# Finer PE/DVE hand-off over three PSUM z banks, block sums packed into one bank, and twelve raw quads partly staged in the accumulator tile

A Trainium2 kernel in raw Bass, reviewed for correctness before it was run.

## The reference

~~~python
import numpy as np
import jax
import jax.numpy as jnp
def _softmax(x, axis=-1):
    return jax.nn.softmax(x, axis=axis)
def _gelu(x):
    return jax.nn.gelu(x, approximate=True)
def _silu(x):
    return jax.nn.silu(x)
def _sigmoid(x):
    return jax.nn.sigmoid(x)
def _layernorm(x, axis=-1, eps=1e-05):
    m = jnp.mean(x, axis=axis, keepdims=True)
    v = jnp.var(x, axis=axis, keepdims=True)
    return (x - m) / jnp.sqrt(v + eps)
def _scatter_add(tgt, idx, src, axis=0):
    return tgt.at[idx].add(src)
def _segment_sum(src, seg, n):
    return jax.ops.segment_sum(src, seg, n)
kernel_name = 'mk_gnn_preln_d1_gnn_r8_ac0864'
def setup_inputs(seed: int=0):
    np.random.seed(seed)
    _w = jnp.asarray
    def _rec_inputs():
        import jax
        import jax.numpy as jnp
        _gk = jax.random.key(seed)
        x = -0.0005121 + 1.001 * jax.random.normal(jax.random.fold_in(_gk, 1), (12500, 64), jnp.float32)
        src = jax.random.randint(jax.random.fold_in(_gk, 2), (200000,), 0, 12500, jnp.int32)
        dst = jnp.minimum((12500 * jax.random.uniform(jax.random.fold_in(_gk, 3), (200000,)) ** 2.0).astype(jnp.int32), 99999)
        _o = jnp.argsort(dst, stable=True)
        src = src[_o]
        dst = dst[_o]
        return (x, src, dst)
    x, src, dst = _rec_inputs()
    def _L0_gnn_setup():
        import jax, jax.numpy as jnp
        import numpy as np
        N_NODES = 6250
        N_EDGES = 100000
        D_FEAT = 64
        D_HID = 128
        key = jax.random.key(seed)
        k_hid, k_w1, k_w2, k_src, k_dst = jax.random.split(key, 5)
        hid = jax.random.normal(k_hid, (N_NODES, D_FEAT), dtype=jnp.float32)
        W1 = jax.random.normal(k_w1, (2 * D_FEAT, D_HID), dtype=jnp.float32) * (1.0 / np.sqrt(2 * D_FEAT))
        b1 = jnp.zeros((D_HID,), dtype=jnp.float32)
        W2 = jax.random.normal(k_w2, (D_HID, D_FEAT), dtype=jnp.float32) * (1.0 / np.sqrt(D_HID))
        b2 = jnp.zeros((D_FEAT,), dtype=jnp.float32)
        src_idx = jax.random.randint(k_src, (N_EDGES,), 0, N_NODES, dtype=jnp.int64 if jax.config.jax_enable_x64 else jnp.int32)
        dst_idx = jax.random.randint(k_dst, (N_EDGES,), 0, N_NODES, dtype=jnp.int64 if jax.config.jax_enable_x64 else jnp.int32)
        return {'hid': hid, 'W1': W1, 'b1': b1, 'W2': W2, 'b2': b2, 'src_idx': src_idx, 'dst_idx': dst_idx}
    _L0_gnn_all = _L0_gnn_setup()
    _L0_gnn_in = {k: v for k, v in _L0_gnn_all.items() if k in ('W1', 'b1', 'W2', 'b2')}
    del _L0_gnn_all
    return {'x': x, 'src': src, 'dst': dst, 'L0_gnn_W1': _L0_gnn_in['W1'], 'L0_gnn_b1': _L0_gnn_in['b1'], 'L0_gnn_W2': _L0_gnn_in['W2'], 'L0_gnn_b2': _L0_gnn_in['b2']}
def reference(x, src, dst, L0_gnn_W1, L0_gnn_b1, L0_gnn_W2, L0_gnn_b2):
    import jax
    import jax.numpy as jnp
    def _L0_gnn_ref(hid, W1, b1, W2, b2, src_idx, dst_idx):
        import jax, jax.numpy as jnp
        import numpy as np
        N_NODES = 6250
        N_EDGES = 100000
        D_FEAT = 64
        D_HID = 128
        n_nodes = hid.shape[0]
        e = jnp.concatenate([hid[src_idx], hid[dst_idx]], axis=1)
        m = jax.nn.relu(e @ W1 + b1) @ W2 + b2
        s = jax.ops.segment_sum(m, dst_idx, num_segments=n_nodes)
        cnt = jax.ops.segment_sum(jnp.ones((m.shape[0],), dtype=m.dtype), dst_idx, num_segments=n_nodes)
        return s / jnp.maximum(cnt, 1.0)[:, None]
    h = jnp.maximum(_layernorm(x, axis=-1), 0.0)
    x = x + _L0_gnn_ref(h, L0_gnn_W1, L0_gnn_b1, L0_gnn_W2, L0_gnn_b2, src, dst)
    return x
_drawn_inputs = setup_inputs
def setup_inputs(seed=0):
    import zlib
    import numpy as np
    out = dict(_drawn_inputs(seed))
    spreads = {'L0_gnn_b1': (0.0, 0.1), 'L0_gnn_b2': (0.0, 0.1)}
    factors = {}
    for name, (base, spread) in spreads.items():
        noise = np.random.default_rng([zlib.crc32(name.encode()), seed]).standard_normal(out[name].shape)
        drawn = base * np.exp(spread * noise) if base else spread * noise
        out[name] = jnp.asarray(drawn.astype(out[name].dtype))
    for name, factor in factors.items():
        out[name] = (out[name] * factor).astype(out[name].dtype)
    return out
~~~

## The kernel before

This version passed the check below.

Parts that the change does not touch are left out, as marked.

~~~python
import math
from contextlib import ExitStack
import concourse.bass as bass
from concourse import mybir
F32 = mybir.dt.float32
BF16 = mybir.dt.bfloat16
I32 = mybir.dt.int32
ALU = mybir.AluOpType
U16 = mybir.dt.uint16
ACT = mybir.ActivationFunctionType
AX = mybir.AxisListType
NODES, FEAT, HID, EDGES = 12500, 64, 128, 200000
EPS = 1e-5
NP = 125
NT = NODES // NP
PAIRS = NT // 2
SPLIT = 112
UNIT = 4
UNITS = -(-PAIRS // UNIT)
LOADS = (0, 1, 3, 6, 9, UNITS)
STAGES, HS = 4, 2
WIN = 128
QE = 512
QUADS = -(-EDGES // QE)
FULL = EDGES // QE
REST = EDGES - FULL * QE
CHUNKS = -(-EDGES // 128)
QT = -(-QUADS // 128)
RAW, RAW_A = 10, 6
SLOTS, RING = 36, 26
AHEAD_LEAST, AHEAD_STEP = 8, 48
WINDOWS = 8
COUNTS = 16
Q0 = 26
COUPLES = -(-(QUADS - Q0) // 2)
GROUP_SIZES = ((126, 4), (320, 2), (QT * 128, 1))
def groups():
    first, sizes = Q0, []
# ... lines 39 to 43 left out
GROUPS = groups()
GROUP = [None] * Q0 + [i for i, quads in enumerate(GROUPS) for _ in quads]
def couple(m):
    return range(Q0 + 2 * m, min(Q0 + 2 * m + 2, QUADS))
def couple_of(n):
    return (n - Q0) // 2
BLOCKS = []
# ... lines 51 to 55 left out
BLOCK = [k for m in range(COUPLES) for k, groups_k in enumerate(BLOCKS) if GROUP[Q0 + 2 * m] in groups_k]
BLOCK_END = [couple_of(GROUPS[groups_k[-1]][-1]) for groups_k in BLOCKS]
PARTS = [sorted({GROUP[n] for n in couple(m)}) for m in range(COUPLES)]
def parts_to(m):
    return sum(len(p) for p in PARTS[:m])
def groups_to(k):
    return sum(len(p) for p in BLOCKS[:k])
FAR = 255.0
PAD = 65535
MOST = NODES // WIN + 2
ACOLS = 12800
BT = 4
BATCHES = NT // BT
LATE = 4
RISE = NODES / (EDGES / QE) ** 2
# ... lines 71 to 77 left out
MEAN_BLOCK = [min(BLOCK[couple_of(last_quad(b))] + 1, len(BLOCKS) - 1) for b in range(BATCHES)]
BEFORE, AFTER = 0.75, 1.75
# ... lines 80 to 82 left out
DENSE = max(near(n)[-1] for n in range(Q0)) + 1
NC = 4 * Q0
HIGH_DIGITS = -(-NODES // 512)
PER_GROUP = 125 // HIGH_DIGITS
DGROUPS = -(-DENSE // PER_GROUP)
TALLIES = [(i, 4 * n + c) for i in range(DGROUPS) for n in range(Q0) for c in range(4)
           if near(n)[0] < PER_GROUP * (i + 1) and near(n)[-1] >= PER_GROUP * i]
TALLY_FIRST = [min(p for p, (i, _) in enumerate(TALLIES) if i == k) for k in range(DGROUPS)]
TALLY_LAST = [max(p for p, (i, _) in enumerate(TALLIES) if i == k) for k in range(DGROUPS)]
ROUND_TALLIES, TALLY_ROUND, TALLY_PLACES = 5, 3, 10
# ... lines 93 to 97 left out
SPAN = 1024
SPANS = -(-NODES // SPAN)
TAIL = NODES - SPAN * (SPANS - 1)
BUFFERS = 6
PRODUCT_ROUND = tally_round(len(TALLIES) - 1) + 7
SPAN_ROUNDS = [10] * (SPANS - 1) + [5]
SPAN_FIRST = [PRODUCT_ROUND + sum(SPAN_ROUNDS[:k]) for k in range(SPANS)]
PRODUCT_LAST = PRODUCT_ROUND + sum(SPAN_ROUNDS) - 1
SPREAD_FROM = PRODUCT_ROUND
MEMBER_FROM = PRODUCT_ROUND
# ... lines 108 to 115 left out
MEAN_AT_OF = [BLOCK_END[k] + 2 for k in MEAN_BLOCK]
# ... lines 117 to 120 left out
ORDER = sorted(range(BATCHES), key=lambda b: MEAN_AT_OF[b])
MEAN_AT = [MEAN_AT_OF[b] for b in ORDER]
assert len(set(MEAN_AT)) == BATCHES
STORED = (0, 4, 8, 12, 16, 20, 23, 24, BATCHES)
STORES = sorted((1 + max(ORDER.index(b) for b in range(first, to)), first, to) for first, to in zip(STORED, STORED[1:]))
def gnn_kernel(nc, x, src, dst, W1, b1, W2, b2, out):
    p_table = nc.dram_tensor("p_table", [NODES, HID], F32).ap()
    q_table = nc.dram_tensor("q_table", [NODES + WIN, HID], F32).ap()
    rel_table = nc.dram_tensor("rel_table", [QT * 128, QE], BF16).ap()
    tally_table = nc.dram_tensor("tally_table", [DGROUPS * PER_GROUP * HIGH_DIGITS, 512], U16).ap()
    ctx = ExitStack()
    with ctx:
        def sb(name, shape, dt=F32):
            return ctx.enter_context(nc.sbuf_tensor(name, shape, dt))
        def sem(name):
            return ctx.enter_context(nc.semaphore(name))
# ... lines 137 to 161 left out
        NE = QT * QE
        ZERO_DVE, ZERO_ACT = (2 * NE, 2 * NE + 3800), (2 * NE + 3800, 2 * NE + 6600)
# ... lines 164 to 179 left out
        idx_raw = sb("idx_raw", [128, 4 * RAW], I32)
        src_e = sb("src_e", [128, QT * 512], I32)
        rel_e = sb("rel_e", [128, QT * 512])
        rel_q = sb("rel_q", [128, QT, QE], BF16)
        rows_of = [rel_q[:, :, :].rearrange("p t e -> p (t e)"), rows_b[:, :]]
        g = sb("g", [128, SLOTS, 4 * HID])
        slots = g[:, :, :].rearrange("p k c -> p (k c)")
        P_AT, UNIT_COLS = RAW * 512, 2 * UNIT * HID
        HT_AT = SLOTS * 512 - PAIRS * NP
        RAW_AT = HT_AT - 4 * RAW * FEAT
        HT_SLOT, RAW_SLOT = HT_AT // 512, RAW_AT // 512
        p_stage = [slots[0:NP, P_AT + k * UNIT_COLS:P_AT + (k + 1) * UNIT_COLS] for k in range(STAGES)]
        ht = slots[:, HT_AT:HT_AT + PAIRS * NP].rearrange("p (b n) -> p b n", n=NP)
        raw_h = slots[:, RAW_AT:RAW_AT + 4 * RAW * FEAT].rearrange("p (j f) -> p j f", f=FEAT)
        def above_ring(at, words, dt):
            at += RING * 512
            return slots[:, at:at + words].bitcast(dt)
        low_digits = slots[:, RING * 512:RING * 512 + 512]
        low_hot = [above_ring(512 + 256 * k, 256, BF16) for k in range(TALLY_PLACES)]
        high_hot = [above_ring(3072 + 64 * k, 64, BF16)[:, 0:125] for k in range(TALLY_PLACES)]
        tally_stage = above_ring(3712, 256, U16)[0:125, :]
        q_dense = above_ring(3712, 128, F32)[0:DENSE, :]
        tally_row = [above_ring(512 * k, 512, U16) for k in range(BUFFERS)]
# ... lines 203 to 215 left out
        w1_flat = w1[:, :, :, :].rearrange("p a b h -> p (a b h)")
        qw = [(work if k < 4 else w1_flat)[:, HID * (k % 4):HID * (k % 4 + 1)] for k in range(WINDOWS)]
        member = work[:, 512:2560].rearrange("p (k c w) -> p k c w", k=2, c=8)
        spreads = [work[:, 2560 + 1024 * k:2560 + 1024 * (k + 1)] for k in range(2)]
        windows_of = member[0:1, 1, 0:4, :].rearrange("o c w -> o (c w)").bitcast(I32)
        z_all = [ctx.enter_context(nc.psum_tensor(f"z{i}", [128, 1024], F32)) for i in range(2)]
        single = [ctx.enter_context(nc.psum_tensor(f"bank{i}", [128, 512], F32))[:, :] for i in (2, 3, 6, 7)]
        halves = [z[:, 512 * k:512 * (k + 1)] for z in z_all for k in range(2)]
        bank = halves[0:2] + single[0:2] + halves[2:4] + single[2:4]
        u_bank, turn_bank = bank[2:4], bank[4]
        o = bank[7][0:NP, WIN:WIN + BT * (FEAT + 1)].rearrange("p (t f) -> p t f", t=BT)
        o_last = bank[5][0:NP, WIN:WIN + BT * (FEAT + 1)].rearrange("p (t f) -> p t f", t=BT)
        v_bank = bank[6][0:FEAT + 1, 0:2 * WIN]
        v_last = bank[4][0:FEAT + 1, 0:2 * WIN]
        columns_p = bank[7][:, 0:WIN]
        z, turned = z_all
        tally_bank = [turned[:, 512 * k:512 * (k + 1)] for k in range(2)]
        h_bank, rows_bank = bank[0:2], (bank[2:4], bank[4:6])
        idents, consts, pads, w1_zero, eps_there, zeroed, fold_done = sems(
            "idents consts pads w1_zero eps_there zeroed fold_done")
        w_in, b1_in, w2_in, b2_in, idx_in, src_in, dst_in, q_pad = sems(
            "w_in b1_in w2_in b2_in idx_in src_in dst_in q_pad")
        x_in = [sem(f"x_in{n}") for n in range(len(LOADS) - 1)]
        stats_done, two_done, diff_done, var_done, sq_done, m2_done, std_done, rstd_done, shift_done = sems(
            "stats_done two_done diff_done var_done sq_done m2_done std_done rstd_done shift_done")
        h_done, ht_psum, ht_done, p_psum, q_psum, p_staged, q_staged = sems(
# ... lines 242 to 282 left out
        def edges_of(table, t):
            if t == 0:
                return table[:, t, :].rearrange("q (e c) -> q c e", c=4)
            return table[:, t, :].rearrange("q (c e) -> q c e", c=4)
        def chunks_of(n):
            return CHUNKS - 4 * n if n == QUADS - 1 else 4
        def unit_pairs(u):
            return min(UNIT, PAIRS - UNIT * u)
        def banks_of(u):
            return -(-unit_pairs(u) // 2)
        def banks_to(u):
            return sum(banks_of(k) for k in range(u))
        def all_out(k):
            return 32 * len(range(k, UNITS, STAGES))
        def slot(n):
            return (n - Q0) % RING
        def o_of(i):
            return o_last if i == BATCHES - 1 else o
        def v_of(k):
            return v_last if k == len(BLOCKS) - 1 else v_bank
        def fars_to(m):
            return max(m - SPREAD_FROM, 0) + max(m - MEMBER_FROM, 0)
        def chunks_in(m):
            return sum(chunks_of(n) for n in couple(m))
        def rows_of_p(m):
            k = slot(Q0 + 2 * m)
            return g[:, k:k + 2, :].rearrange("p k c -> p (k c)")[:, 0:HID * chunks_in(m)]
        def rows_landed(m):
            rounds, k = divmod(m, RING // 2)
            return 128 * (rounds - (2 * k < RAW)) + 16 * chunks_in(m)
        def first_nodes(eng, n):
            _, nodes = nc.values_load_multi_w_load_instructions(
# ... lines 315 to 327 left out
        def first_rows_in(eng):
            eng.wait_ge(raw_p_done, RAW)
            for k in range(RAW // 2, RING // 2):
                eng.wait_ge(gathered[k], 128)
        def items(eng, per_quad, per_window, after=None):
            count_items = eng.alloc_register("items")
            eng.reg_mov(count_items, 1)
# ... lines 335 to 346 left out
        def _(sp):
            def load_edges(what, to, loaded):
# ... lines 349 to 352 left out
                sp.dma_start(to[0:rows, QT - 1, :],
                             what[at:at + rows * QE].rearrange("(p e) -> p e", e=QE)).then_inc(loaded, 16)
                sp.dma_start(to[rows:rows + 1, QT - 1, 0:REST],
                             what[FULL * QE:EDGES].rearrange("(p e) -> p e", p=1)).then_inc(loaded, 16)
            sp.dma_start(idx_raw[:, :].rearrange("p (n c) -> p n c", c=4),
                         src[Q0 * QE:(Q0 + RAW) * QE].rearrange("(n p c) -> p n c", p=128, c=4)).then_inc(idx_in, 16)
            for n, (u, to) in enumerate(zip(LOADS, LOADS[1:])):
                b = slice(UNIT * u, min(UNIT * to, PAIRS))
# ... lines 361 to 365 left out
            def store_units(table, stage, staged, stored):
                for u in range(UNITS):
                    b = slice(UNIT * u, UNIT * u + unit_pairs(u))
                    rows = stage[u % STAGES].rearrange("p (b h) -> p b h", h=2 * HID)[:, 0:unit_pairs(u), :]
                    sp.wait_ge(staged, banks_to(u + 1))
                    sp.dma_start(table[0:SPLIT, b, :], rows[0:SPLIT]).then_inc(stored[u % STAGES], 16)
                    sp.dma_start(table[SPLIT:NP, b, :], rows[SPLIT:NP]).then_inc(stored[u % STAGES], 16)
            store_units(p_v, p_stage, p_staged, p_out)
            sp.wait_ge(pads, 2)
# ... lines 375 to 384 left out
            def store_means(k):
                means_done, b, to = STORES[k]
                tiles, s = pairs(xs[:, BT * b:BT * to, :]), slice(BT * b // 2, BT * to // 2)
                sp.wait_ge(mean_done, means_done)
                sp.dma_start(out_v[0:SPLIT, s, :], tiles[0:SPLIT]).then_inc(out_done, 16)
                sp.dma_start(out_v[SPLIT:NP, s, :], tiles[SPLIT:NP]).then_inc(out_done, 16)
            def load_window(i, first):
                k = i % WINDOWS
                if i >= WINDOWS:
                    sp.wait_ge(zq_done, couple_of(GROUPS[i - WINDOWS][-1]) + 1)
                sp.dma_start(qw[k], q_table[bass.ds(first, WIN), :]).then_inc(window_in[k], 16)
            def load_rows(j):
                if j >= 2:
                    sp.wait_ge(spread_done, parts_to(2 * (j - 1)))
                sp.dma_start(rows_of[j % 2], rel_table[Q0 + 4 * j:Q0 + 4 * j + 4, :]
                             .rearrange("(o q) e -> o (q e)", o=1)
                             .to_broadcast([128, 4 * QE])).then_inc(rows_there[j % 2], 16)
            def store_tallies(i):
                sp.wait_ge(tally_staged, i + 1)
# ... lines 404 to 456 left out
            def general():
                def load_general(n, j, m):
                    low_n = sp.value_load(base_i[0:1, bass.ds(n, 1)], min_val=0, max_val=NODES - 1)
                    at = window_start(sp, low_n, j)
                    sp.wait_ge(item_done, m)
                    sp.dma_start(qw[0], q_table[bass.ds(at, WIN), :]).then_inc(w_loaded, 16)
                items(sp, None, load_general)
                for k in range(len(STORES)):
                    store_means(k)
            if_one_window(sp, fast, general)
            sp.wait_ge(out_done, 32 * len(STORES))
        @block.gpsimd
        def _(pool):
            nc.gpsimd.memset(ident[:, :], 0.0).then_inc(idents, 1)
            pool.wait_ge(idents, 1)
            nc.gpsimd.affine_select(out=ident[:, :], in_=ident[:, :], compare_op=ALU.not_equal, fill=1.0,
                                    base=0, pattern=[[-1, 128]], channel_multiplier=1).then_inc(idents, 1)
            nc.gpsimd.iota(columns[:, :], pattern=[[1, WIN]], base=0, channel_multiplier=0,
                           allow_small_or_imprecise_dtypes=True).then_inc(consts, 1)
            nc.gpsimd.iota(rows_f[:, :], pattern=[[0, 1]], base=0, channel_multiplier=1,
                           allow_small_or_imprecise_dtypes=True).then_inc(consts, 1)
            nc.gpsimd.iota(shift[:, :], pattern=[[WIN, MOST]], base=0, channel_multiplier=0,
                           allow_small_or_imprecise_dtypes=True).then_inc(consts, 1)
            pool.wait_ge(idx_in, 16)
            for n in range(RAW):
                for j in range(4 * n, 4 * n + 4):
                    nc.gpsimd.indirect_dma_start(
                        out=raw_h[:, j, :], out_offset=None, in_=x,
                        in_offset=bass.IndirectOffsetOnAxis(ap=idx_raw[:, j:j + 1], axis=0)).then_inc(raw_in[n >= RAW_A], 16)
            for k in range(STAGES):
                pool.wait_ge(p_out[k], all_out(k))
            def gather(n):
                r = n - Q0
                if r == RAW or n % 128 == 0:
                    pool.wait_ge(src_table, n // 128 + 1)
                if r == RAW_SLOT:
                    pool.wait_ge(raw_psum, RAW // 2)
                if r == HT_SLOT:
                    pool.wait_ge(q_psum, UNITS)
                if r >= RING and (r - RING) % 4 == 0:
                    ahead = max(AHEAD_LEAST, RING - 4 * ((r - RING) // AHEAD_STEP))
                    pool.wait_ge(u_psum, (r - ahead) // 2 + 2)
                for j in range(chunks_of(n)):
                    nc.gpsimd.indirect_dma_start(
                        out=g[:, slot(n), j * HID:(j + 1) * HID], out_offset=None, in_=p_table,
                        in_offset=bass.IndirectOffsetOnAxis(ap=src_e[:, 4 * n + j:4 * n + j + 1], axis=0))\
                        .then_inc(gathered[slot(n) // 2], 16)
            def fast():
                for n in range(Q0 + RING, QUADS):
                    gather(n)
            def general():
                first_rows_in(pool)
                pool.wait_ge(src_table, QT)
                for n in range(QUADS):
                    pool.wait_ge(rows_used, n + 1)
                    for j in range(4):
                        nc.gpsimd.indirect_dma_start(
# ... lines 514 to 520 left out
        def _(act):
            nc.scalar.preload_act_table(ACT.Sqrt)
            act.wait_ge(w1_zero, 1)
            for half in (0, 1):
                act.dma_start(w1[FEAT * half:FEAT * (half + 1), half, :, :],
                              W1.rearrange("(a f) h -> f a h", a=2)).then_inc(w_in, 16)
            act.dma_start(b1_all[:, :], b1.rearrange("(o h) -> o h", o=1).to_broadcast([NP, HID])).then_inc(b1_in, 16)
            act.dma_start(w2[:, :], W2).then_inc(w2_in, 16)
            act.wait_ge(fold_done, 1)
            act.dma_start(fold[FEAT:FEAT + 1, 0:FEAT], b2.rearrange("(o f) -> o f", o=1)).then_inc(b2_in, 16)
            act.wait_ge(zeroed, 1)
            def no_sums(at, to):
# ... lines 533 to 535 left out
            act.wait_ge(eps_there, 1)
            def root_of(n, rows, to):
                act.wait_ge(m2_done, n + 1)
                nc.scalar.activation(to, to, ACT.Sqrt, bias=eps[0:rows, :], scale=1.0 / FEAT).then_inc(std_done, 1)
# ... lines 540 to 573 left out
            def raw_p_of(n):
                act.wait_ge(raw_p_psum, n + 1)
                nc.scalar.copy(g[:, n, :], bank[6 + n % 2][:, :]).then_inc(raw_p_done, 1)
            root_of(len(LOADS) - 1, 128, r_var[:, 0:4 * RAW_A])
            for r in range(RAW // 2):
# ... lines 579 to 604 left out
                act.wait_ge(u_psum, m - 1)
                for c in range(chunks_in(m)):
                    last = nc.scalar.activation(member[:, m % 2, c, :], columns[:, :], ACT.Abs,
                                                bias=rel_e[:, NC + 8 * m + c:NC + 8 * m + c + 1], scale=-1.0)
                last.then_inc(far_done, 1)
                act.wait_ge(far_done, fars_to(m + 1))
                to = member[:, m % 2, 0:chunks_in(m), :]
                nc.scalar.activation(to, to, ACT.Relu, bias=1.0, scale=-1.0)
            def relu(m):
                act.wait_ge(z_done, m + 1)
                nc.scalar.activation(rows_of_p(m), rows_of_p(m), ACT.Relu).then_inc(r_done, 1)
            def copy_sums(k):
                w = WIN * len(BLOCKS[k])
                act.wait_ge(u_psum, BLOCK_END[k] + 1)
                nc.scalar.copy(sums_u[:, k % 2, 0:w], u_bank[k % 2][:, 0:w]).then_inc(u_copied, 1)
            def far_low_of(p):
                if p >= TALLY_PLACES:
                    act.wait_ge(tallied, p - TALLY_PLACES + 1)
                j = TALLIES[p][1]
# ... lines 624 to 673 left out
        def _(dve):
# ... lines 675 to 682 left out
            def squares_of(n, st, a_two, a_diff, a_var):
# ... lines 684 to 690 left out
                dve.wait_ge(sq_done, n + 1)
                nc.vector.tensor_tensor(a_var, a_var, a_diff, ALU.add).then_inc(m2_done, 1)
            def scales_of(n, a_two, a_std, a_rstd, a_shift):
                dve.wait_ge(std_done, n + 1)
# ... lines 695 to 725 left out
                normalise(u)
                if u + 1 in LOADS[1:-1]:
                    load_scales(LOADS.index(u + 1))
                if u == 6:
                    dve.wait_ge(src_in, 48)
                    nc.vector.tensor_copy(src_f[:, 0, :], src_i[:, 0, :]).then_inc(src_cast, 1)
            def raw_scales(n, at, to):
                dve.wait_ge(raw_in[at > 0], 64 * (to - at))
                for j in range(4 * at, 4 * to):
                    last = nc.vector.bn_stats(raw_stats[:, j, :], raw_h[:, j, :])
                last.then_inc(stats_done, 1)
                s = slice(4 * at, 4 * to)
                squares_of(n, raw_stats[:, s, :], r_two[:, s], r_diff[:, s], r_var[:, s])
                scales_of(n, r_two[:, s], r_var[:, s], r_rstd[:, s], r_shift[:, s])
                rows = raw_h[:, s, :]
                nc.vector.tensor_tensor(rows, rows, r_rstd[:, s].unsqueeze(2).to_broadcast([128, 4 * (to - at), FEAT]),
                                        ALU.mult).then_inc(raw_scaled, 1)
                dve.wait_ge(raw_scaled, 1 + (at > 0))
                dve.wait_ge(shift_done, n + 1)
                nc.vector.tensor_tensor(rows, rows, r_shift[:, s].unsqueeze(2).to_broadcast([128, 4 * (to - at), FEAT]),
                                        ALU.add).then_inc(raw_h_done, 1)
            def q_of(u):
                dve.wait_ge(q_psum, u + 1)
                if u >= STAGES:
                    dve.wait_ge(q_out[u % STAGES], 32 * (u // STAGES))
                for m in range(banks_of(u)):
                    nc.vector.tensor_tensor(q_stage[u % STAGES][:, 512 * m:512 * (m + 1)]
                                            .rearrange("p (t h) -> p t h", h=HID),
                                            rows_bank[(UNITS + u) % 2][m][0:NP, :].rearrange("p (t h) -> p t h", h=HID),
                                            b1_all[:, :].unsqueeze(1).to_broadcast([NP, 4, HID]),
                                            ALU.add).then_inc(q_staged, 1)
            raw_scales(len(LOADS) - 1, 0, RAW_A)
            nc.vector.tensor_copy(src_f[:, 1:QT, :], src_i[:, 1:QT, :]).then_inc(src_cast, 1)
# ... lines 759 to 765 left out
            dve.wait_ge(dst_cast, 1)
            nc.vector.tensor_reduce(low[:, :], dst_f[:, :, :], AX.X, ALU.min).then_inc(low_done, 1)
            nc.vector.tensor_reduce(high[:, 0:QT - 1], dst_f[:, 0:QT - 1, :], AX.X, ALU.max).then_inc(high_done, 1)
            nc.vector.scalar_tensor_tensor(real[:, :], dst_f[:, QT - 1, :], float(PAD), dst_f[:, QT - 1, :],
# ... lines 770 to 773 left out
            for t in range(QT):
                nc.vector.tensor_scalar(limit[:, t:t + 1], rows_f[:, :], float(128 * t - LATE), 0.0,
                                        ALU.add, ALU.max).then_inc(limit_done, 1)
            dve.wait_ge(limit_done, QT)
            nc.vector.scalar_tensor_tensor(limit[:, :], limit[:, :], RISE, limit[:, :],
# ... lines 779 to 815 left out
            dve.wait_ge(dense_range, 5)
            nc.vector.tensor_tensor(above, edge, high[0:Q0, 0:1], ALU.is_lt).then_inc(dense_range, 1)
            dve.wait_ge(dense_range, 6)
            nc.vector.tensor_tensor(below, below, above, ALU.add).then_inc(dense_range, 1)
            dve.wait_ge(dense_range, 7)
            nc.vector.scalar_tensor_tensor(worst[0:Q0, 0:1], below, float(WIN), worst[0:Q0, 0:1],
                                           ALU.mult, ALU.add).then_inc(worst_done, 1)
            for t in range(QT):
                nc.vector.tensor_scalar(rel_q[:, t, :].rearrange("q (c e) -> q c e", c=4), edges_of(dst_f, t),
                                        low_group[:, t:t + 1], FAR, ALU.subtract, ALU.min).then_inc(row_table, 1)
            dve.wait_ge(span_psum, 2)
            nc.vector.tensor_copy(worst_i[:, :], bank[2][0:1, :]).then_inc(worst_done_i, 1)
            dve.wait_ge(worst_done_i, 1)
            nc.vector.tensor_reduce(widest[:, :], worst_i[:, 0:QUADS], AX.X, ALU.max).then_inc(widest_done, 1)
            nc.vector.tensor_copy(spans_i[:, :], bank[1][0:1, :]).then_inc(span_done_i, 1)
            nc.vector.tensor_copy(base_i[:, :], base[0:1, :]).then_inc(windows, 1)
            for t in range(QT):
# ... lines 833 to 840 left out
            def spread_of(m):
                dve.wait_ge(rows_there[m // 2 % 2], 16 * (m // 4 + 1))
                at = 0
                for k, i in enumerate(PARTS[m]):
# ... lines 845 to 847 left out
                    nc.vector.tensor_scalar(spreads[m % 2][:, at:at + w], rows_of[m // 2 % 2][:, row:row + w], rows_f[:, :],
                                            0.0, ALU.is_equal, ALU.add, accum_out=count[:, j:j + 1]).then_inc(spread_done, 1)
                    at += w
            def members_of(m):
                if m >= 2:
                    dve.wait_ge(u_psum, m - 1)
                nc.vector.tensor_tensor(member[:, m % 2, :, :],
                                        columns_p.unsqueeze(1).to_broadcast([128, 8, WIN]),
                                        rel_e[:, NC + 8 * m:NC + 8 * m + 8].unsqueeze(2).to_broadcast([128, 8, WIN]),
                                        ALU.is_equal)
            def add_rows(m):
                dve.wait_ge(zq_done, m + 1)
                if 2 * m < RAW:
                    dve.wait_ge(raw_p_done, 2 * m + 2)
                else:
                    dve.wait_ge(gathered[slot(Q0 + 2 * m) // 2], rows_landed(m))
                nc.vector.tensor_tensor(rows_of_p(m), z[:, 0:HID * chunks_in(m)], rows_of_p(m), ALU.add)\
                    .then_inc(z_done, 1)
            def add_sums(k, firsts):
                dve.wait_ge(v_psum, k + 1)
                for j, i in enumerate(BLOCKS[k]):
                    if j:
                        dve.wait_ge(v_done, groups_to(k) + j)
                    v = sums[:, bass.ds(firsts[(GROUPS[i][0] - Q0) % 8], WIN)]
                    nc.vector.tensor_tensor(v, v, v_of(k)[:, WIN * j:WIN * (j + 1)], ALU.add).then_inc(v_done, 1)
            def means(i):
                b, k = ORDER[i], i % 2
                dve.wait_ge(o_psum, i + 1)
                if i >= 2:
                    dve.wait_ge(mean_done, i - 1)
                nc.vector.tensor_scalar(most[:, k, :], o_of(i)[:, :, FEAT], 1.0, None, ALU.max).then_inc(most_done, 1)
                dve.wait_ge(most_done, i + 1)
                nc.vector.reciprocal(inverse[:, k, :], most[:, k, :]).then_inc(inverse_done, 1)
# ... lines 881 to 1002 left out
        def _(pe):
# ... lines 1004 to 1036 left out
            def products_q(u):
                pe.wait_ge(p_staged, banks_to(min(UNITS, UNITS - 1 + u)))
                if u >= 2:
                    pe.wait_ge(q_staged, banks_to(u - 1))
                products(u, 1, q_psum, rows_bank[(UNITS + u) % 2])
            def turn_raw(r):
                pe.wait_ge(raw_h_done, 1 + (2 * r >= RAW_A))
                if r < 2:
                    pe.wait_ge(ht_done, UNITS)
                else:
                    pe.wait_ge(raw_turned, r - 1)
                for k in range(4):
                    j = 8 * r + 2 * k
                    last = nc.tensor.transpose(h_bank[r % 2][:, 128 * k:128 * (k + 1)],
                                               raw_h[:, j:j + 2, :].rearrange("p j f -> p (j f)"), ident[:, :])
                last.then_inc(raw_psum, 1)
            def products_raw(n):
                pe.wait_ge(raw_turned, n // 2 + 1)
                if n < 2:
                    pe.wait_ge(src_table, 1)
                else:
                    pe.wait_ge(raw_p_done, n - 1)
                for k in range(2):
                    last = nc.tensor.matmul(bank[6 + n % 2][:, 256 * k:256 * (k + 1)], raw_t[:, n // 2 % 2, 2 * (n % 2) + k, :],
# ... lines 1061 to 1070 left out
            pe.wait_ge(src_cast, 2)
            pe.wait_ge(raw_p_done, RAW)
            for t in range(1, QT):
                if t >= 3:
                    pe.wait_ge(src_table, t - 1)
                turn_edges(src_f, t, bank[6 + t % 2], src_psum)
            pe.wait_ge(low_done, 1)
            pe.wait_ge(raw_turned, RAW // 2)
            for t in range(QT):
                last = nc.tensor.matmul(bank[0][:, 128 * t:128 * (t + 1)], low[:, t:t + 1].to_broadcast([128, 128]),
# ... lines 1081 to 1090 left out
            pe.wait_ge(dst_cast, 1)
            pe.wait_ge(base_done, 1 + len(GROUP_SIZES))
            turn_edges(dst_f, 0, bank[0], dst_psum)
            pe.wait_ge(span_done_i, 1)
            turn_edges(dst_f, 1, bank[1], dst_psum)
            for t in range(2, QT):
                pe.wait_ge(dst_table, t - 1)
                turn_edges(dst_f, t, bank[t % 2], dst_psum)
            pe.wait_ge(w2_in, 16)
            pe.wait_ge(b2_in, 16)
            pe.wait_ge(dst_table, QT)
            pe.wait_ge(src_table, QT)
            pe.wait_ge(worst_done_i, 1)
            def spread_q(m):
                pe.wait_ge(spread_done, parts_to(m + 1))
                if m:
                    pe.wait_ge(z_done, m)
                for n in couple(m):
                    i = GROUP[n]
                    if n == GROUPS[i][0]:
                        pe.wait_ge(window_in[i % WINDOWS], 16 * (i // WINDOWS + 1))
                    for c in range(chunks_of(n)):
                        at = 512 * (n % 2) + 128 * c
                        last = nc.tensor.matmul(z[:, at:at + HID], spreads[m % 2][:, at:at + 128],
                                                qw[i % WINDOWS], start=True, stop=True)
                last.then_inc(zq_done, 1)
            def sum_edges(m):
                pe.wait_ge(r_done, m + 1)
                k = BLOCK[m]
                for n in couple(m):
                    i = GROUP[n]
                    at = WIN * BLOCKS[k].index(i)
                    for c in range(chunks_of(n)):
                        last = nc.tensor.matmul(u_bank[k % 2][:, at:at + WIN], g[:, slot(n), HID * c:HID * (c + 1)],
# ... lines 1125 to 1127 left out
            def turn_counts(v, parts, at):
                for j in parts:
                    nc.tensor.matmul(v[FEAT:FEAT + 1, at:at + WIN], count[:, j % COUNTS:j % COUNTS + 1], ident[:, :],
                                     start=j == parts[0], stop=j == parts[-1])
            def times_w2(k):
                if k and k < len(BLOCKS) - 1:
                    pe.wait_ge(v_done, groups_to(k))
                for j, i in enumerate(BLOCKS[k]):
                    parts = [parts_to(m) + p for m in range(COUPLES) for p, of in enumerate(PARTS[m]) if of == i]
# ... lines 1137 to 1139 left out
                nc.tensor.matmul(v_of(k)[0:FEAT, 0:w], w2[:, :], sums_u[:, k % 2, 0:w],
                                 start=True, stop=True).then_inc(v_psum, 1)
            def turn_sums(i):
                b = ORDER[i]
                if 0 < i < BATCHES - 1:
# ... lines 1145 to 1166 left out
            def turn_p(k):
                pe.wait_ge(p_rows_in, 16 * (k + 1) if k < SPANS - 1 else 16 * (k + 2))
                if k:
                    pe.wait_ge(product_done, DENSE * k)
# ... lines 1171 to 1176 left out
            def dense(m):
                if m == TALLY_ROUND - 1:
                    pe.wait_ge(q_dense_in, 16)
                    nc.tensor.transpose(tally_bank[1][:, 0:DENSE], q_dense, ident[0:DENSE, 0:DENSE]).then_inc(q_dense_psum, 1)
                for p in tallies(m - 1):
                    tally(p)
# ... lines 1183 to 1193 left out
                if m == PRODUCT_LAST + 1:
                    pe.wait_ge(added_done, 3)
                    for i in range(DGROUPS):
                        at, to = PER_GROUP * i, min(PER_GROUP * (i + 1), DENSE)
                        nc.tensor.matmul(tally_bank[1][FEAT:FEAT + 1, at:to], edges_d[:, i:i + 1], of_node[:, 0:to - at],
                                         start=True, stop=True)
                    nc.tensor.matmul(tally_bank[1][0:FEAT, 0:DENSE], w2[:, :], by_count, start=True, stop=True)\
                        .then_inc(v_dense_psum, 1)
            def fast():
                spread_q(0)
                for m in range(COUPLES + 3):
                    if m - 1 in (COUPLES - 2, COUPLES - 1):
                        sum_edges(m - 1)
                    if 2 <= m < COUPLES + 2 and m - 2 == BLOCK_END[BLOCK[m - 2]]:
                        times_w2(BLOCK[m - 2])
                    if 1 <= m < COUPLES - 1:
                        sum_edges(m - 1)
                    if m + 1 < COUPLES:
                        spread_q(m + 1)
                    dense(m)
                    for i in range(BATCHES):
                        if MEAN_AT[i] == m:
                            pe.wait_ge(v_done, groups_to(MEAN_BLOCK[ORDER[i]] + 1))
                            if ORDER[i] == 0:
                                pe.wait_ge(dense_added, 1)
                            turn_sums(i)
            def general():
                def window_general(n, j, m):
                    loads = pe.to_reg(m * 16)
                    pe.wait_ge(m_made, m)
                    for c in range(4):
                        last = nc.tensor.transpose(turn_bank[:, 128 * c:128 * (c + 1)], member[:, 0, c, :], ident[:, :])
                    last.then_inc(m_turned, 1)
                    pe.wait_ge(m_spread, m)
                    pe.wait_ge(w_loaded, loads)
# ... lines 1229 to 1240 left out
                    nc.tensor.matmul(v_bank[0:FEAT, 0:WIN], w2[:, :], sums_u[:, 0, 0:WIN],
                                     start=True, stop=True).then_inc(v_made, 1)
                items(pe, None, window_general)
                pe.wait_ge(all_added, 1)
# ... lines 1245 to 1247 left out
_INS = ["x", "src", "dst", "L0_gnn_W1", "L0_gnn_b1", "L0_gnn_W2", "L0_gnn_b2"]
def kernel(**inputs):
# ... lines 1250 to 1255 left out
    for name in _INS:
        a = _np.ascontiguousarray(inputs[name])
        arrays[f"in_{name}_dram"] = a
        args.append(nc.dram_tensor(f"in_{name}_dram", a.shape, _mybir.dt.from_np(a.dtype), kind="ExternalInput").ap())
    out = nc.dram_tensor("out_0_dram", [NODES, FEAT], F32, kind="ExternalOutput").ap()
# ... lines 1261 to 1264 left out
~~~

## The change

The edge loop should stall less between the tensor and vector engines. The spread products now rotate by quad over three PSUM banks (0, 1 and 3), with `zq_done` and `z_done` counted per quad. To free the third bank, both block accumulators move into the halves of bank 2, and the tensor engine's loop is reordered so one spread goes ahead of `sum_edges`. `RAW` grows from 10 to 12, with the later raw rows staged in a part of `acc` that is not yet in use, and the end of the loop is unrolled to shorten the tail.

~~~diff
--- before.py
+++ after.py
@@ -25,9 +25,9 @@
 FULL = EDGES // QE
 REST = EDGES - FULL * QE
 CHUNKS = -(-EDGES // 128)
 QT = -(-QUADS // 128)
-RAW, RAW_A = 10, 6
+RAW, RAW_A = 12, 6
 SLOTS, RING = 36, 26
 AHEAD_LEAST, AHEAD_STEP = 8, 48
 WINDOWS = 8
 COUNTS = 16
@@ -185,13 +185,16 @@
         g = sb("g", [128, SLOTS, 4 * HID])
         slots = g[:, :, :].rearrange("p k c -> p (k c)")
         P_AT, UNIT_COLS = RAW * 512, 2 * UNIT * HID
         HT_AT = SLOTS * 512 - PAIRS * NP
-        RAW_AT = HT_AT - 4 * RAW * FEAT
+        RAW_AT = HT_AT - 4 * RAW_A * FEAT
         HT_SLOT, RAW_SLOT = HT_AT // 512, RAW_AT // 512
         p_stage = [slots[0:NP, P_AT + k * UNIT_COLS:P_AT + (k + 1) * UNIT_COLS] for k in range(STAGES)]
         ht = slots[:, HT_AT:HT_AT + PAIRS * NP].rearrange("p (b n) -> p b n", n=NP)
-        raw_h = slots[:, RAW_AT:RAW_AT + 4 * RAW * FEAT].rearrange("p (j f) -> p j f", f=FEAT)
+        raw_parts = [rows.rearrange("p (j f) -> p j f", f=FEAT) for rows in (
+            slots[:, RAW_AT:RAW_AT + 4 * RAW_A * FEAT],
+            acc[:, ZERO_ACT[1]:ZERO_ACT[1] + 4 * (RAW - RAW_A) * FEAT])]
+        assert ZERO_ACT[1] + 4 * (RAW - RAW_A) * FEAT <= ACOLS and P_AT + STAGES * UNIT_COLS <= RAW_AT and RAW_A % 2 == 0
         def above_ring(at, words, dt):
             at += RING * 512
             return slots[:, at:at + words].bitcast(dt)
         low_digits = slots[:, RING * 512:RING * 512 + 512]
@@ -221,15 +224,16 @@
         z_all = [ctx.enter_context(nc.psum_tensor(f"z{i}", [128, 1024], F32)) for i in range(2)]
         single = [ctx.enter_context(nc.psum_tensor(f"bank{i}", [128, 512], F32))[:, :] for i in (2, 3, 6, 7)]
         halves = [z[:, 512 * k:512 * (k + 1)] for z in z_all for k in range(2)]
         bank = halves[0:2] + single[0:2] + halves[2:4] + single[2:4]
-        u_bank, turn_bank = bank[2:4], bank[4]
+        u_bank, turn_bank = [bank[2][:, 2 * WIN * k:2 * WIN * (k + 1)] for k in range(2)], bank[4]
         o = bank[7][0:NP, WIN:WIN + BT * (FEAT + 1)].rearrange("p (t f) -> p t f", t=BT)
         o_last = bank[5][0:NP, WIN:WIN + BT * (FEAT + 1)].rearrange("p (t f) -> p t f", t=BT)
         v_bank = bank[6][0:FEAT + 1, 0:2 * WIN]
         v_last = bank[4][0:FEAT + 1, 0:2 * WIN]
         columns_p = bank[7][:, 0:WIN]
         z, turned = z_all
+        z_of = [bank[0], bank[1], bank[3]]
         tally_bank = [turned[:, 512 * k:512 * (k + 1)] for k in range(2)]
         h_bank, rows_bank = bank[0:2], (bank[2:4], bank[4:6])
         idents, consts, pads, w1_zero, eps_there, zeroed, fold_done = sems(
             "idents consts pads w1_zero eps_there zeroed fold_done")
@@ -293,16 +297,24 @@
         def banks_to(u):
             return sum(banks_of(k) for k in range(u))
         def all_out(k):
             return 32 * len(range(k, UNITS, STAGES))
+        def raw_h(j, k=1):
+            part = j >= 4 * RAW_A
+            at = j - 4 * RAW_A * part
+            return raw_parts[part][:, at:at + k, :]
         def slot(n):
             return (n - Q0) % RING
         def o_of(i):
             return o_last if i == BATCHES - 1 else o
         def v_of(k):
             return v_last if k == len(BLOCKS) - 1 else v_bank
         def fars_to(m):
             return max(m - SPREAD_FROM, 0) + max(m - MEMBER_FROM, 0)
+        def z_quad(n):
+            return z_of[(n - Q0) % len(z_of)][:, 0:HID * chunks_of(n)]
+        def quads_to(m):
+            return min(2 * m, QUADS - Q0)
         def chunks_in(m):
             return sum(chunks_of(n) for n in couple(m))
         def rows_of_p(m):
             k = slot(Q0 + 2 * m)
@@ -390,9 +402,9 @@
                 sp.dma_start(out_v[SPLIT:NP, s, :], tiles[SPLIT:NP]).then_inc(out_done, 16)
             def load_window(i, first):
                 k = i % WINDOWS
                 if i >= WINDOWS:
-                    sp.wait_ge(zq_done, couple_of(GROUPS[i - WINDOWS][-1]) + 1)
+                    sp.wait_ge(zq_done, GROUPS[i - WINDOWS][-1] - Q0 + 1)
                 sp.dma_start(qw[k], q_table[bass.ds(first, WIN), :]).then_inc(window_in[k], 16)
             def load_rows(j):
                 if j >= 2:
                     sp.wait_ge(spread_done, parts_to(2 * (j - 1)))
@@ -480,18 +492,18 @@
             pool.wait_ge(idx_in, 16)
             for n in range(RAW):
                 for j in range(4 * n, 4 * n + 4):
                     nc.gpsimd.indirect_dma_start(
-                        out=raw_h[:, j, :], out_offset=None, in_=x,
+                        out=raw_h(j)[:, 0, :], out_offset=None, in_=x,
                         in_offset=bass.IndirectOffsetOnAxis(ap=idx_raw[:, j:j + 1], axis=0)).then_inc(raw_in[n >= RAW_A], 16)
             for k in range(STAGES):
                 pool.wait_ge(p_out[k], all_out(k))
             def gather(n):
                 r = n - Q0
                 if r == RAW or n % 128 == 0:
                     pool.wait_ge(src_table, n // 128 + 1)
                 if r == RAW_SLOT:
-                    pool.wait_ge(raw_psum, RAW // 2)
+                    pool.wait_ge(raw_psum, RAW_A // 2)
                 if r == HT_SLOT:
                     pool.wait_ge(q_psum, UNITS)
                 if r >= RING and (r - RING) % 4 == 0:
                     ahead = max(AHEAD_LEAST, RING - 4 * ((r - RING) // AHEAD_STEP))
@@ -610,9 +622,9 @@
                 act.wait_ge(far_done, fars_to(m + 1))
                 to = member[:, m % 2, 0:chunks_in(m), :]
                 nc.scalar.activation(to, to, ACT.Relu, bias=1.0, scale=-1.0)
             def relu(m):
-                act.wait_ge(z_done, m + 1)
+                act.wait_ge(z_done, quads_to(m + 1))
                 nc.scalar.activation(rows_of_p(m), rows_of_p(m), ACT.Relu).then_inc(r_done, 1)
             def copy_sums(k):
                 w = WIN * len(BLOCKS[k])
                 act.wait_ge(u_psum, BLOCK_END[k] + 1)
@@ -731,14 +743,14 @@
                     nc.vector.tensor_copy(src_f[:, 0, :], src_i[:, 0, :]).then_inc(src_cast, 1)
             def raw_scales(n, at, to):
                 dve.wait_ge(raw_in[at > 0], 64 * (to - at))
                 for j in range(4 * at, 4 * to):
-                    last = nc.vector.bn_stats(raw_stats[:, j, :], raw_h[:, j, :])
+                    last = nc.vector.bn_stats(raw_stats[:, j, :], raw_h(j)[:, 0, :])
                 last.then_inc(stats_done, 1)
                 s = slice(4 * at, 4 * to)
                 squares_of(n, raw_stats[:, s, :], r_two[:, s], r_diff[:, s], r_var[:, s])
                 scales_of(n, r_two[:, s], r_var[:, s], r_rstd[:, s], r_shift[:, s])
-                rows = raw_h[:, s, :]
+                rows = raw_h(4 * at, 4 * (to - at))
                 nc.vector.tensor_tensor(rows, rows, r_rstd[:, s].unsqueeze(2).to_broadcast([128, 4 * (to - at), FEAT]),
                                         ALU.mult).then_inc(raw_scaled, 1)
                 dve.wait_ge(raw_scaled, 1 + (at > 0))
                 dve.wait_ge(shift_done, n + 1)
@@ -855,19 +867,20 @@
                                         columns_p.unsqueeze(1).to_broadcast([128, 8, WIN]),
                                         rel_e[:, NC + 8 * m:NC + 8 * m + 8].unsqueeze(2).to_broadcast([128, 8, WIN]),
                                         ALU.is_equal)
             def add_rows(m):
-                dve.wait_ge(zq_done, m + 1)
-                if 2 * m < RAW:
-                    dve.wait_ge(raw_p_done, 2 * m + 2)
-                else:
-                    dve.wait_ge(gathered[slot(Q0 + 2 * m) // 2], rows_landed(m))
-                nc.vector.tensor_tensor(rows_of_p(m), z[:, 0:HID * chunks_in(m)], rows_of_p(m), ALU.add)\
-                    .then_inc(z_done, 1)
+                for n in couple(m):
+                    dve.wait_ge(zq_done, n - Q0 + 1)
+                    if 2 * m < RAW:
+                        dve.wait_ge(raw_p_done, n - Q0 + 1)
+                    elif n == couple(m)[0]:
+                        dve.wait_ge(gathered[slot(n) // 2], rows_landed(m))
+                    rows = g[:, slot(n), 0:HID * chunks_of(n)]
+                    nc.vector.tensor_tensor(rows, z_quad(n), rows, ALU.add).then_inc(z_done, 1)
             def add_sums(k, firsts):
                 dve.wait_ge(v_psum, k + 1)
                 for j, i in enumerate(BLOCKS[k]):
-                    if j:
+                    if j or k == len(BLOCKS) - 1:
                         dve.wait_ge(v_done, groups_to(k) + j)
                     v = sums[:, bass.ds(firsts[(GROUPS[i][0] - Q0) % 8], WIN)]
                     nc.vector.tensor_tensor(v, v, v_of(k)[:, WIN * j:WIN * (j + 1)], ALU.add).then_inc(v_done, 1)
             def means(i):
@@ -1047,9 +1060,9 @@
                     pe.wait_ge(raw_turned, r - 1)
                 for k in range(4):
                     j = 8 * r + 2 * k
                     last = nc.tensor.transpose(h_bank[r % 2][:, 128 * k:128 * (k + 1)],
-                                               raw_h[:, j:j + 2, :].rearrange("p j f -> p (j f)"), ident[:, :])
+                                               raw_h(j, 2).rearrange("p j f -> p (j f)"), ident[:, :])
                 last.then_inc(raw_psum, 1)
             def products_raw(n):
                 pe.wait_ge(raw_turned, n // 2 + 1)
                 if n < 2:
@@ -1100,20 +1113,19 @@
             pe.wait_ge(b2_in, 16)
             pe.wait_ge(dst_table, QT)
             pe.wait_ge(src_table, QT)
             pe.wait_ge(worst_done_i, 1)
-            def spread_q(m):
+            def spread_q(n):
+                m, i = couple_of(n), GROUP[n]
                 pe.wait_ge(spread_done, parts_to(m + 1))
-                if m:
-                    pe.wait_ge(z_done, m)
-                for n in couple(m):
-                    i = GROUP[n]
-                    if n == GROUPS[i][0]:
-                        pe.wait_ge(window_in[i % WINDOWS], 16 * (i // WINDOWS + 1))
-                    for c in range(chunks_of(n)):
-                        at = 512 * (n % 2) + 128 * c
-                        last = nc.tensor.matmul(z[:, at:at + HID], spreads[m % 2][:, at:at + 128],
-                                                qw[i % WINDOWS], start=True, stop=True)
+                if n - Q0 >= len(z_of):
+                    pe.wait_ge(z_done, n - Q0 + 1 - len(z_of))
+                if n == GROUPS[i][0]:
+                    pe.wait_ge(window_in[i % WINDOWS], 16 * (i // WINDOWS + 1))
+                for c in range(chunks_of(n)):
+                    at = 512 * (n % 2) + 128 * c
+                    last = nc.tensor.matmul(z_quad(n)[:, 128 * c:128 * c + HID], spreads[m % 2][:, at:at + 128],
+                                            qw[i % WINDOWS], start=True, stop=True)
                 last.then_inc(zq_done, 1)
             def sum_edges(m):
                 pe.wait_ge(r_done, m + 1)
                 k = BLOCK[m]
@@ -1199,25 +1211,36 @@
                                          start=True, stop=True)
                     nc.tensor.matmul(tally_bank[1][0:FEAT, 0:DENSE], w2[:, :], by_count, start=True, stop=True)\
                         .then_inc(v_dense_psum, 1)
             def fast():
-                spread_q(0)
-                for m in range(COUPLES + 3):
-                    if m - 1 in (COUPLES - 2, COUPLES - 1):
-                        sum_edges(m - 1)
-                    if 2 <= m < COUPLES + 2 and m - 2 == BLOCK_END[BLOCK[m - 2]]:
+                def turn_batch(i):
+                    pe.wait_ge(v_done, groups_to(MEAN_BLOCK[ORDER[i]] + 1))
+                    if ORDER[i] == 0:
+                        pe.wait_ge(dense_added, 1)
+                    turn_sums(i)
+                for n in couple(0):
+                    spread_q(n)
+                for m in range(COUPLES):
+                    if m >= 2 and m - 2 == BLOCK_END[BLOCK[m - 2]]:
                         times_w2(BLOCK[m - 2])
-                    if 1 <= m < COUPLES - 1:
+                    if m + 1 < COUPLES:
+                        spread_q(couple(m + 1)[0])
+                    if m:
                         sum_edges(m - 1)
                     if m + 1 < COUPLES:
-                        spread_q(m + 1)
+                        for n in couple(m + 1)[1:]:
+                            spread_q(n)
                     dense(m)
                     for i in range(BATCHES):
                         if MEAN_AT[i] == m:
-                            pe.wait_ge(v_done, groups_to(MEAN_BLOCK[ORDER[i]] + 1))
-                            if ORDER[i] == 0:
-                                pe.wait_ge(dense_added, 1)
-                            turn_sums(i)
+                            turn_batch(i)
+                sum_edges(COUPLES - 1)
+                assert BLOCK_END[-2:] == [COUPLES - 2, COUPLES - 1]
+                for k in (len(BLOCKS) - 2, len(BLOCKS) - 1):
+                    times_w2(k)
+                for i in range(BATCHES):
+                    if MEAN_AT[i] >= COUPLES:
+                        turn_batch(i)
             def general():
                 def window_general(n, j, m):
                     loads = pe.to_reg(m * 16)
                     pe.wait_ge(m_made, m)
~~~

## The check

The check is the build for the chip, then a run in the instruction-level simulator with its race detector on. The run must end, and the outputs must be finite and agree with the reference within bounds. The ways it can end:

A. it passes
B. a data race: two accesses to the same memory (SBUF, PSUM or DRAM) that nothing orders, a PSUM bank conflict among them
C. a semaphore race: a wait that different increments can meet, or an increment or clear that is not ordered with a wait and can change what the wait sees
D. deadlock or hang: instructions wait on each other for ever, whether the build finds the cycle, the simulator stops, or the run times out
E. NaN or inf turns up in an output or on the way
F. wrong values: finite, but they differ from the reference by more than the check allows
G. a read of memory that was never written or still holds another tile's data, or an access out of bounds
H. the build refuses the kernel: no space, an operand or instruction that the hardware rules do not allow, or a check of the builder such as low-precision accumulation
I. the chip stops the program with an error

## The review, before the run

Basic numbers: QUADS = 391, Q0 = 26 and COUPLES = 183. The last couple (m = 182) holds only quad 390, with three chunks.

**Raw rows.**
- `P_AT` = 6144, so the stages end at 10240. `RAW_AT` = 12182 − 1536 = 10646, so the new assert holds. `RAW_SLOT` = 20.
- `pe.wait_ge`-style guarding on the pool side, `pool.wait_ge(raw_psum, RAW_A // 2)`, covers j = 0..23, which is exactly the part left in `slots`.
- The second part is `acc[:, 10696:12232]`, inside 12800.
- `raw_in` counts are 64·6 for each part. `turn_raw(3)` is the first to need `raw_h_done` 2, and no transpose pair straddles the parts.
- The clearing of `acc` beyond `ZERO_ACT[1]` is not shown. It must come after the transposes, which leaves some residual risk.

**z rotation.**
- Quad q uses bank 0, 1 or 3. `pe.wait_ge(z_done, n - Q0 + 1 - len(z_of))` means quad q−3 has been read before its bank is rewritten.
- `add_rows` waits for `zq_done` per quad. `relu` waits for `quads_to(m + 1)`, capped at 365. `load_window` is converted to quad units.
- Setup reads of bank 3 by DVE precede `spread_of` in DVE order, and PE waits for `spread_done`. `p_staged` covers the earlier P evacuation. Safe.
- A weak wait remains possible only if a line not shown still counts couples.

**Deadlock.**
- The first spread of couple m+1 now precedes `sum_edges(m-1)`. It needs `z_done` ≥ 2m, which `sum_edges(m-1)` needs through `relu` anyway, and it needs `spread_of(m+1)`.
- This is safe unless that spread is queued behind a wait on `u_psum` ≥ m. The gather's run-ahead closes no cycle.

**v and sums at the tail.**
- Both `times_w2` calls now precede the late batches. The last uses `v_last` in bank 4, and `add_sums` gained the missing `v_done` wait. Safe.

**u accumulators: the place that deserves the least trust.**
- Before, `u_bank = bank[2:4]` gave consecutive blocks separate banks. Now both are halves of `bank[2]`.
- Accumulation stays right. A later group's start clears only written-bits, and the earlier block is already finished.
- Bank exclusion is different. The PSUM page of the Trainium skill says a PE write and a ScalarE read in one bank and quadrant collide even at disjoint columns, so halves give no protection.
- `copy_sums(k)` on ACT reads half k%2 after `u_psum` reaches `BLOCK_END[k] + 1`. The next block's `sum_edges` writes the other half.
- `sum_edges` shows only one wait, `pe.wait_ge(r_done, m + 1)`. Inside the loop, protection comes from `times_w2(BLOCK[m - 2])` standing before `sum_edges(m - 1)`. It consumes `sums_u`, so it must wait for that copy.
- The unrolled tail breaks this order. At m = 182 PE runs `sum_edges(181)`. It then runs `sum_edges(COUPLES - 1)`, and only afterwards `times_w2` for the last two blocks.
- The new assert says those blocks end at 181 and 182. So couple 182 starts a new block in the other half of bank 2, exactly when ACT is released to copy the block of couple 181.
- Only `r_done` ≥ 183 could order the two. Quad 390's spread is issued at m = 181, so `relu(182)` can finish before `sum_edges(181)` does.
- The order is safe only if ACT issues `copy_sums` of block 181 before `relu(182)`. That would serialise relu, sum and copy on every one-couple block.
- The old code put the last two `sum_edges` calls ahead of `times_w2`. That suggests relu runs ahead of the copy. It was harmless then because the banks differed.
- PE's three matmuls into bank 2 and ACT's copy out of bank 2 are therefore probably unordered.

**Rest.** Each DVE add takes one PSUM operand, shapes match for the three-chunk quad, and numerics are unchanged. SBUF grows by only a few hundred bytes.

Chances: A 31%, B 50%, C 2%, D 7%, E 1%, F 4%, G 2%, H 2%, I 1%.

Forecast: B

## The result

The version failed with a data race.

~~~text
PsumBankConflict: PSUM bank conflict (core 0): Activation READ(bank2) and the earlier PE WRITE(bank2) both use PSUM bank 4, partitions 0-31, and nothing orders them: the earlier instruction is PE instruction #3959 and engine Activation is only synchronized with PE instructions through #3956. Two engines may not access one 2048-byte PSUM bank within the same 32-partition quadrant at the same time, reads included and whether or not their bytes overlap (here partitions 0-127 on PE and 0-127 on Activation): the bank is one single-ported RAM per partition and the hardware does not arbitrate. On trn2 the NEFF runs to completion and NRT reports TRAINIUM_NC_ERROR_TYPE_PSUM_COLLISION (NRT_EXEC_COMPLETED_WITH_ERR, code 1004), a colliding read can return corrupted data and a colliding Activation or DVE write is mostly dropped; measured for every pairing of a PE write, an Activation read or write and a DVE read or write in one block, clean across quadrants and across banks. Order the two with a semaphore wait, or put them on different banks. (neuron-cc's scheduler fences such pairs, in a pass concourse does not run; Tile serializes the accesses to each PSUM bank.)
Prior Instruction I-30338 :  PE Matmult out=[dt.float32@bank2_set+256:[[512, 128], [1, 128]]] in=[dt.float32@work_set+768:[[4608, 128], [1, 128]], dt.float32@g_set+256:[[18432, 128], [1, 128]]] start_tensor_calc=False stop_tensor_calc=True tile_size=(128, 128) tile_position=(0, 0)  update:S[u_psum]++1
Current Instruction I-17273 : ACT TensorCopy wait:S[u_psum]>=182 out=[dt.float32@sums_u_set:[[512, 128], [1, 256]]] in=[dt.float32@bank2_set:[[512, 128], [1, 256]]]  update:S[u_copied]++1
~~~

## The repair

A later version passed the same check. Against the failing version:

~~~diff
--- before.py
+++ after.py
@@ -1123,18 +1123,20 @@
                     pe.wait_ge(window_in[i % WINDOWS], 16 * (i // WINDOWS + 1))
                 for c in range(chunks_of(n)):
                     at = 512 * (n % 2) + 128 * c
                     last = nc.tensor.matmul(z_quad(n)[:, 128 * c:128 * c + HID], spreads[m % 2][:, at:at + 128],
                                             qw[i % WINDOWS], start=True, stop=True)
                 last.then_inc(zq_done, 1)
             def sum_edges(m):
                 pe.wait_ge(r_done, m + 1)
                 k = BLOCK[m]
+                if k and (m == 0 or BLOCK[m - 1] < k):
+                    pe.wait_ge(u_copied, k)
                 for n in couple(m):
                     i = GROUP[n]
                     at = WIN * BLOCKS[k].index(i)
                     for c in range(chunks_of(n)):
                         last = nc.tensor.matmul(u_bank[k % 2][:, at:at + WIN], g[:, slot(n), HID * c:HID * (c + 1)],
                                                 member[:, m % 2, 4 * (n % 2) + c, :], start=n == GROUPS[i][0] and c == 0,
                                                 stop=n == GROUPS[i][-1] and c == chunks_of(n) - 1)
                 last.then_inc(u_psum, 1)
             def turn_counts(v, parts, at):
~~~

## Why

**The fault.** The change puts both block accumulators into one PSUM bank:

`u_bank, turn_bank = [bank[2][:, 2 * WIN * k:2 * WIN * (k + 1)] for k in range(2)], bank[4]`

Before, `u_bank` was `bank[2:4]`, so consecutive blocks used different banks. ACT could copy one block out while PE summed the next, and no wait was needed between the two.

**Which instructions met.** The PE instruction can be counted out from its operands.
- `work_set+768` is 256 into `member`. That is buffer 0, chunk place 2, so the couple and the quad are even and c = 2.
- `g_set+256` is slot 0, chunk 2.
- It carries `stop_tensor_calc=True` at c = 2, so the quad has three chunks. Only quad 390 has three, since 1563 − 4·390 = 3. Its slot is (390 − 26) % 26 = 0, as required.

So this is the last matmul of `sum_edges(182)`. It writes columns 256 to 383, in the second half of the tensor (`bank2_set+256`). The message calls this PSUM bank 4 because `z0` and `z1` take the first four banks.

The ACT instruction is `copy_sums` for the block with `BLOCK_END[k] + 1` = 182, that is, the block ending at couple 181. It reads columns 0 to 255, the other half of the same bank.

**Why nothing orders them.** In the new tail PE runs `sum_edges(181)` in the loop at m = 182. It then runs `sum_edges(COUPLES - 1)`, and only afterwards `times_w2` for the last two blocks.

The assert `BLOCK_END[-2:] == [COUPLES - 2, COUPLES - 1]` means couple 182 opens a new block. The only wait visible in `sum_edges` is `pe.wait_ge(r_done, m + 1)`, here 183. In the run that wait was met before the copy, because the PE write is the earlier access. So `relu(182)` stands ahead of the copy in ACT's in-order stream, and `r_done` proves nothing about the copy.

In the other direction, the copy's wait on `u_psum` reaches only to the end of couple 181. That fits the message: ACT knows PE through #3956, and the write is #3959.

Inside the loop the order is different. There `times_w2(BLOCK[m - 2])` stands before `sum_edges(m - 1)`, which opens the next block. If it waits for the copy whose result it uses (its wait is in lines left out), the loop was already ordered.

The old code also ran its last two `sum_edges` calls before their `times_w2`. It passed with separate banks. The fault therefore needs the shared bank and, if `times_w2` holds that wait, this tail order as well.

**The repair.** At the first couple of each block after block 0, `sum_edges` now does `pe.wait_ge(u_copied, k)`. `copy_sums` increments `u_copied` once per block, so the value k means blocks 0 to k−1 have left the bank. At couple 182 PE now waits for the very copy in the message.

This is a cure. It adds a real order from the ACT read to the PE write. It closes no cycle: that copy needs `u_psum` 182, already issued by `sum_edges(181)`. The rest of ACT's path up to the copy also does not need `sum_edges(182)`, as the passing run shows. At earlier blocks the wait is probably redundant. The `m == 0` clause has no effect as long as couple 0 lies in block 0.

Nothing in the repair touches `RAW`, the z rotation or the `acc` staging, and the repaired version passed with them in place.

**Not settled.** The output printed shows one conflict, at the last block boundary, and none at an earlier one. The evidence does not show what the outputs would have been.

## On a chip

Yes, if the two overlap in time: the PSUM page of the Trainium skill reports that a ScalarE read colliding with a PE write in one bank and quadrant raises status 1004 and mostly returns wrong data, even at disjoint columns. The copied sums of the block ending at couple 181 could then be corrupted; how often the two would really overlap here was not run.

## The review in hindsight

The review was right in both letter and place. The deciding step was to treat the two halves of `bank[2]` as one bank. It then looked for what orders `copy_sums` before the next block's `sum_edges`. It found the in-loop protection in the position of `times_w2` and saw that "The unrolled tail breaks this order." It named couples 181 and 182, the three matmuls and the ACT copy; the tool message names that copy and the last of those matmuls.

One step was indirect. ACT's program order is in lines left out, so it argued that the old PE order "suggests relu runs ahead of the copy". That old order was safe with separate banks whichever came first on ACT, so it was weak evidence. The run shows the conclusion was correct.

## What to carry to other kernels

When two double-buffered PSUM accumulators are packed into one bank, the buffers no longer separate the engines: PE writing one half and ACT reading the other in the same quadrant still conflict unless something orders them. Find the wait that orders each evacuation before the next group's first matmul, and put it at that matmul so that it does not depend on where another call stands. Check unrolled tails and special last iterations separately, because an order that the loop body gave by position can be missing there.
